# A change to a kernel

A Trainium2 kernel in raw Bass. Each change is traced through the code before it is run; then its result is given, and at the end why.

## The inputs

From the reference program:

~~~python
kernel_name = 'mk_seq_preln_d2_jaxref_r8_07df1a'
~~~

The reference program's inputs, by name, type and shape:

~~~text
L0_attn_x: float32 [4, 1024, 256]
L0_attn_W_Q: float32 [256, 256]
L0_attn_W_K: float32 [256, 256]
L0_attn_W_V: float32 [256, 256]
L0_attn_W_O: float32 [256, 256]
L0_ffn_gate_w: float32 [32, 256]
L0_ffn_gate_bias: float32 [32]
L0_ffn_fc1_w: float32 [128, 256]
L0_ffn_fc2_w: float32 [256, 128]
L0_ffn_w1: float32 [32, 128, 128]
L0_ffn_w2: float32 [32, 128, 128]
L0_ffn_shared_up_w: float32 [512, 256]
L0_ffn_shared_down_w: float32 [256, 512]
L1_attn_slope_rate: float32 [16, 1, 1]
L1_attn_w_qkv: float32 [256, 6144]
L1_attn_w_gate: float32 [256, 2048]
L1_attn_w_out: float32 [2048, 256]
L1_attn_rms_weight: float32 [2048]
L1_ffn_gate_weight: float32 [128, 256]
L1_ffn_gate_up_proj: float32 [48, 192, 256]
L1_ffn_down_proj: float32 [48, 256, 96]
L1_ffn_old_to_new: int32 [128]
~~~

## The kernel

This version passes the check below. Parts that the changes do not touch are left out, as marked.

~~~python
import itertools
from contextlib import ExitStack
import concourse.bass as bass
from concourse import mybir
F32 = mybir.dt.float32
F32R = mybir.dt.float32r
BF16 = mybir.dt.bfloat16
U32 = mybir.dt.uint32
I32 = mybir.dt.int32
ALU = mybir.AluOpType
ACT = mybir.ActivationFunctionType
AX = mybir.AxisListType
# ... lines 13 to 15 left out
BATCH, SEQ = 4, 1024
# ... lines 17 to 19 left out
CHUNKS = T // CHUNK
# ... lines 21 to 73 left out
def attention_inputs_phase(nc, a, x, X, raw, q_parts, k_parts, v_rows, QR, KR, V, ident, identb, mask_q):
    R, G8 = 2 * KD, CHUNKS
    with Phase(nc, "inp") as ph:
# ... lines 77 to 161 left out
        def _(act):
            act.preload_act_table(ACT.Sqrt)
            def roots(g):
                act.wait_ge(var_ready, g + 1)
                nc.scalar.activation(std[:, cols_of(g)], std[:, cols_of(g)], ACT.Sqrt).then_inc(std_ready, 1)
            def make_rows(g):
                if g >= 2:
                    act.wait_ge(transposed, g - 1)
                act.wait_ge(scale_ready, g + 1)
                for j, t in enumerate(tiles_of(g)):
                    ins = nc.scalar.activation(rows[:, g % 2, j, :], X[:, t, :], ACT.Identity,
                                               bias=shift[:, t:t + 1], scale=rstd[:, t:t + 1])
                ins.then_inc(rows_ready, 1)
# ... lines 175 to 197 left out
            roots(0)
            make_rows(0)
            roots(1)
# ... lines 201 to 203 left out
            make_rows(1)
            act.wait_ge(v_set, 1)
            for g in range(CHUNKS):
                if g + 2 < CHUNKS:
                    roots(g + 2)
# ... lines 209 to 217 left out
                if g + 2 < CHUNKS:
                    make_rows(g + 2)
# ... lines 220 to 223 left out
        def _(dve):
            def variances(g):
                if g % (XN // TPC) == 0:
                    dve.wait_ge(x_in[g // (XN // TPC)], 16)
                for t in tiles_of(g):
                    nc.vector.bn_stats(stats[:, t, :], X[:, t, :]).then_inc(stats_ready, 1)
                dve.wait_ge(stats_ready, (g + 1) * TPC)
                for t in tiles_of(g):
                    nc.vector.bn_aggr(mv[:, t, :], stats[:, t, :]).then_inc(mv_ready, 1)
                dve.wait_ge(mv_ready, (g + 1) * TPC)
                nc.vector.tensor_scalar(std[:, cols_of(g)], mv[:, cols_of(g), 1], 1.0e-5, None, ALU.add)\
                    .then_inc(var_ready, 1)
            def scales(g):
                dve.wait_ge(std_ready, g + 1)
                nc.vector.reciprocal(rstd[:, cols_of(g)], std[:, cols_of(g)]).then_inc(rstd_ready, 1)
                dve.wait_ge(rstd_ready, g + 1)
                nc.vector.scalar_tensor_tensor(shift[:, cols_of(g)], mv[:, cols_of(g), 0], -1.0, rstd[:, cols_of(g)],
                                               ALU.mult, ALU.mult).then_inc(scale_ready, 1)
# ... lines 242 to 253 left out
            variances(0)
            scales(0)
            variances(1)
            scales(1)
# ... lines 258 to 260 left out
            variances(2)
            for g in range(CHUNKS):
                if g + 2 < CHUNKS:
                    scales(g + 2)
                if g + 1 < CHUNKS:
                    make_low(g + 1)
                for r in range(R):
                    remainder(g, r)
                    if r == 1 and g + 3 < CHUNKS:
                        variances(g + 3)
# ... lines 271 to 315 left out
def score_phase(nc, q_parts, k_parts, v_rows, max_rows, QR, KR, V, AO, ident, identb, mask_q, slope, decays, kdec,
# ... lines 317 to 360 left out
    with Phase(nc, "score") as ph:
# ... lines 362 to 558 left out
        def _(act):
            act.preload_act_table(ACT.Exp)
# ... lines 561 to 651 left out
EXPERTS, LAT, INTER, SHARED = 32, 128, 128, 512
# ... lines 653 to 656 left out
def front_phase(nc, a, AO, X, LH, LL, first_w, roots, ident, out, odd, rows):
# ... lines 658 to 662 left out
    with Phase(nc, "front") as ph:
# ... lines 664 to 732 left out
        def _(sp):
# ... lines 734 to 750 left out
            for c in range(CHUNKS):
                sp.wait_ge(act_ro, c + 1)
                sp.dma_start(roots[c], rootT[:, c % 2]).then_inc(stored[c % 2], 16)
# ... lines 754 to 887 left out
        def _(act):
# ... lines 889 to 914 left out
            def normalise(g):
                act.wait_ge(var_ready, g + 1)
                nc.scalar.activation(std[:], std[:], ACT.Sqrt).then_inc(std_ready, 1)
# ... lines 918 to 931 left out
            def square_roots(b):
                act.wait_ge(positive, b + 1)
                nc.scalar.activation(root[:], root[:], ACT.Sqrt).then_inc(rooted, 1)
# ... lines 935 to 978 left out
        def _(dve):
# ... lines 980 to 1000 left out
            def variances(g):
                if g >= 1:
                    dve.wait_ge(lines_ready, g)
                for t in range(TPC):
                    dve.wait_ge(dve_p, tile(g, t) + 1)
                    nc.vector.bn_stats(stats[:, t, :], X[:, tile(g, t), :]).then_inc(stats_ready, 1)
                for t in range(TPC):
                    dve.wait_ge(stats_ready, tile(g, t) + 1)
                    nc.vector.bn_aggr(mv[:, t, :], stats[:, t, :]).then_inc(mv_ready, 1)
                dve.wait_ge(mv_ready, tile(g, TPC))
                ts(std[:], mv[:, :, 1], 1.0e-5, None, ALU.add).then_inc(var_ready, 1)
            def scales(g):
                dve.wait_ge(std_ready, g + 1)
                nc.vector.reciprocal(rstd[:], std[:]).then_inc(rstd_ready, 1)
                dve.wait_ge(rstd_ready, g + 1)
                nc.vector.scalar_tensor_tensor(shift[:], mv[:, :, 0], -1.0, rstd[:], ALU.mult, ALU.mult)\
                    .then_inc(scale_ready, 1)
# ... lines 1018 to 1076 left out
            for i in range(CHUNKS + 1):
# ... lines 1078 to 1092 left out
                if at_a is not None:
                    add_projection(at_a)
                    variances(at_a)
# ... lines 1096 to 1101 left out
                if at_a is not None:
                    scales(at_a)
# ... lines 1104 to 1123 left out
WG = 8
def experts_phase(nc, X, LH, LL, roots, views, wraw, fc2, W1H, W1L, W2H, W2L):
# ... lines 1126 to 1131 left out
    with Phase(nc, "experts") as ph:
# ... lines 1133 to 1157 left out
        def _(sp):
            def load(g, q):
                src = roots[bass.ds(g, 1), q * QE:(q + 1) * QE, :].rearrange("o e n -> o (e n)")
# ... lines 1161 to 1351 left out
def latent_moe_layer(nc, a, X, AO, held, ident, out, odd, rows):
    with ExitStack() as c:
        LH = c.enter_context(nc.sbuf_tensor("B_LH", [P, T], F32R))
        LL = c.enter_context(nc.sbuf_tensor("B_LL", [P, T], F32R))
        wraw = c.enter_context(nc.sbuf_tensor("B_wraw", [P, 2, 2, WG, P], F32))
        fc2 = c.enter_context(nc.sbuf_tensor("B_fc2", [P, D], F32))
        roots = nc.dram_tensor("B_roots", (CHUNKS, EXPERTS, CHUNK), F32, kind="Internal").ap()
        views = (a["L0_ffn_w1"].rearrange("e l i -> l e i"), a["L0_ffn_w2"].rearrange("e i l -> i e l"))
        first = [(wraw[:, 0, w], views[w][:, 0:WG, :]) for w in range(2)]
        first += [(fc2[:], a["L0_ffn_fc2_w"])]
        front_phase(nc, a, AO, X, LH, LL, first, roots, ident, out, odd, rows)
# ... lines 1363 to 1365 left out
        experts_phase(nc, X, LH, LL, roots, views, wraw, fc2, W1H, W1L, W2H, W2L)
def linear_attention_phase(nc, X, XH, XL, ident, raw, wo_raw, dec_in, w_qkv, w_gate, w_out, rms_w, decays, kdec, bdec,
                           acc, rs, x_rows, x_first, later):
    H, DH, BLK = LH, 128, LBLK
    NBLK = SEQ // BLK
    HD = H * DH
    B4 = BATCH
    with Phase(nc, "lin") as ph:
# ... lines 1374 to 1381 left out
        o2sum = ph.sb("o2sum", [P, NBLK, B4, BLK])
# ... lines 1383 to 1424 left out
        xh = XH[:].rearrange("p k (b c l) -> p k b c l", b=B4, c=NBLK)
        xl = XL[:].rearrange("p k (b c l) -> p k b c l", b=B4, c=NBLK)
        acc_v = acc[:].rearrange("p (b c) n -> p b c n", b=B4)
        x_v = X[:].rearrange("p (b c) n -> p b c n", b=B4)
        EARLY = 2
        rows = x_first.rearrange("p (u b) n -> p u b n", b=B4)
        RUNS_OF = ((0, EARLY), (EARLY, NBLK))
# ... lines 1432 to 1435 left out
        HP, TURNS = H // 2, 2 * NBLK
        LAST = NBLK - 1
# ... lines 1438 to 1440 left out
        def after(c, j):
            return (c, 1) if j == 0 else ((c + 1) % NBLK, 0)
# ... lines 1443 to 1445 left out
        def _(sp):
# ... lines 1447 to 1458 left out
            for c in range(NBLK):
                sp.dma_start(to_rows[c], x_v[:, :, c, :]).then_inc(saved_first if c < EARLY else saved_rest, 16)
# ... lines 1461 to 1475 left out
            def head_pair(g, following):
                for c, j in itertools.product(range(NBLK), range(2)):
# ... lines 1478 to 1489 left out
            sp.wait_ge(saved_first, 16 * EARLY)
            sp.wait_ge(saved_rest, 16 * (NBLK - EARLY))
            sp.wait_ge(pe_t, KD * NBLK)
# ... lines 1493 to 1502 left out
            sp.wait_ge(k_in[0], 16 * QUADS * (HP * LAST + 2))
            sp.wait_ge(k_out[1], 16 * (HP * LAST + 1))
            sp.wait_ge(k_in[1], 16 * QUADS * (HP * LAST + 1))
        @block.gpsimd
        def _(pool):
            nc.gpsimd.memset(o2sum[:], 0.0).then_inc(sum_set, 1)
            pool.wait_ge(sum_set, 1)
            give_credit(pool, pool_qd, pool_sum)
            with pool.Fori(0, HP) as g:
                for c, j in itertools.product(range(NBLK), range(2)):
                    i = g * TURNS + 2 * c + j
                    pool.wait_ge(act_q, done(i))
                    pool.wait_ge(pe_o, done(i - 1))
                    if c == 0:
                        pool.wait_ge(dec_ready, g + 1)
                    nc.gpsimd.tensor_tensor(qd[:], qT[:, j],
                                            dec[:, j, 0:1, :].to_broadcast([P, B4, BLK]), ALU.mult).then_inc(pool_qd, 1)
                    pool.wait_ge(act_sq, done(i))
                    pool.wait_ge(pool_sum, done(i - 1))
                    nc.gpsimd.tensor_tensor(o2sum[:, c], o2sum[:, c], o2[:], ALU.add).then_inc(pool_sum, 1)
        @block.scalar
        def _(act):
            act.preload_act_table(ACT.Sqrt)
            give_credit(act, act_q, act_k, act_v, act_g, act_sq, act_goh)
            def roots(run):
                cols = slice(RUNS_OF[run][0] * B4, RUNS_OF[run][1] * B4)
                act.wait_ge(var_ready, run + 1)
                nc.scalar.activation(std[:, cols], std[:, cols], ACT.Sqrt).then_inc(std_ready, 1)
            def make_rows(c):
                act.wait_ge(scale_ready, 1 if c < EARLY else 2)
                if c >= 2:
                    act.wait_ge(pe_t, KD * (c - 1))
                for b in range(B4):
                    t = c * B4 + b
                    ins = nc.scalar.activation(rows[:, c % 2, b], x_v[:, b, c, :], ACT.Identity, bias=shift[:, t:t + 1],
                                               scale=rstd[:, t:t + 1])
                ins.then_inc(rows_ready, 1)
            def high(c, k):
                act.wait_ge(pe_t, KD * c + k + 1)
                nc.scalar.activation(xh[:, k, :, c, :], turned_rows(c, k), ACT.Copy).then_inc(act_xh, 1)
            def weights_high(load):
                act.wait_ge(w_in, (load + 1) * 64)
                act.wait_ge(pe_g, done(load * TURNS - 1))
                act.wait_ge(pe_v, done(load * TURNS - 1))
                for pair in PARTS:
                    nc.scalar.activation(WH[:, pair], raw[:, pair], ACT.Copy).then_inc(wh_ready, 1)
            def queries(n, u):
                act.wait_ge(pe_out1, done(n - 2))
                act.wait_ge(pool_qd, done(n - 2))
                act.wait_ge(pe_q, done(n))
                nc.scalar.activation(qT[:, u], PJ[:, 0], ACT.Silu).then_inc(act_q, 1)
            def keys(n, u):
                act.wait_ge(pe_k, done(n))
                nc.scalar.activation(kT[:, u], PJ[:, 1], ACT.Silu).then_inc(act_k, 1)
            def qk(n, u):
                queries(n, u)
                keys(n, u)
            def values(m, slot, half):
                act.wait_ge(pe_v, done(m))
                nc.scalar.activation(v[:, slot, 2 * half:2 * half + 2, :], VP[:], ACT.Silu).then_inc(act_v, 1)
            def gates(n, u):
                act.wait_ge(dve_go, done(n - 2))
                act.wait_ge(pe_g, done(n))
                nc.scalar.activation(gT[:, u], PJ[:, 0], ACT.Tanh, scale=0.5).then_inc(act_g, 1)
            def square(i):
                act.wait_ge(dve_go, done(i))
                act.wait_ge(pool_sum, done(i - 1))
                nc.scalar.activation(o2[:], O[:], ACT.Square).then_inc(act_sq, 1)
            def gated_high(i):
                act.wait_ge(pe_out1, done(i - 1))
                act.wait_ge(dve_go, done(i))
                nc.scalar.activation(goh[:], go[:], ACT.Copy).then_inc(act_goh, 1)
            roots(0)
            make_rows(0)
            weights_high(0)
            act.preload_act_table(ACT.Silu)
            for k in range(KD):
                high(0, k)
            make_rows(1)
            qk(0, 0)
# ... lines 1583 to 1602 stand in the diff
                        queries(i + 1, 1)
                        gated_high(i)
                        keys(i + 1, 1)
                        square(i)
                        gates(i + 1, 1)
                    elif c < LAST:
                        qk(i + 1, 1 - j)
                        gated_high(i)
                        square(i)
                        values(g * TURNS + 2 * (c + 1) + j, (c + 1) % 2, j)
                        gates(i + 1, 1 - j)
                    else:
                        weights_high(g + 1)
                        gated_high(i)
                        square(i)
                        qk(i + 1, 0)
# ... lines 1619 to 1624 stand in the diff
            act.wait_ge(mean_ready, 1)
            nc.scalar.activation(rs[:], rs[:], ACT.Sqrt).then_inc(root_ready, 1)
        @block.tensor
        def _(pe):
            give_credit(pe, pe_q, pe_k, pe_v, pe_g, pe_s, pe_o, pe_kv, pe_out0, pe_out1)
            def project(bank, w, c, j, sem):
                n = 0
                for a, x in ((WH, xh), (WH, xl), (WL, xh)):
                    for k in range(KD):
                        ins = nc.tensor.matmul(PJ[:, bank], a[:, w, k, j * DH:(j + 1) * DH], x[:, k, :, c, :],
                                               start=(n == 0), stop=(n == 3 * KD - 1))
                        n += 1
                ins.then_inc(sem, 1)
            def project_q(n, c, j, load):
                if (c, j) == (0, 0):
                    pe.wait_ge(wl_ready, 2 * load + 1)
                pe.wait_ge(act_g, done(n - 1))
                project(0, Q, c, j, pe_q)
            def project_k(n, c, j):
                pe.wait_ge(act_k, done(n - 1))
                project(1, K, c, j, pe_k)
            def project_qk(n, c, j, load):
                project_q(n, c, j, load)
                project_k(n, c, j)
            def project_g(n, c, j):
                pe.wait_ge(act_q, done(n))
                project(0, G, c, j, pe_g)
            def project_v(m, c, half, load):
                if c == 0:
                    pe.wait_ge(wl_ready, 2 * load + 2)
                pe.wait_ge(act_v, done(m - 1))
                for b in range(2):
                    n = 0
                    for x, a in ((xh, WH), (xl, WH), (xh, WL)):
                        for k in range(KD):
                            ins = nc.tensor.matmul(VP[:, b, :], x[:, k, 2 * half + b, c, :], a[:, V, k, :],
                                                   start=(n == 0), stop=(n == 3 * KD - 1))
                            n += 1
                ins.then_inc(pe_v, 1)
            def output(i, g, j):
                pe.wait_ge(dve_gol, done(i))
                pe.wait_ge(wo_ready, 2 * g + j + 1)
                for half in range(2):
                    pe.wait_ge(dve_acc[half], done(i - 1))
                    for b in range(2):
                        for n, (x, w) in enumerate(((goh, WOH), (goh, WOL), (gol, WOH))):
                            ins = nc.tensor.matmul(OUT[:, half, b, :], x[:, 2 * half + b, :], w[:, j],
                                                   start=(n == 0), stop=(n == 2))
                    ins.then_inc(pe_out[half], 1)
            def turn_rows(c, k):
                pe.wait_ge(rows_ready, c + 1)
                if c:
                    pe.wait_ge(dve_sd, done(2 * (c - 1)))
                    pe.wait_ge(dve_xl, KD * c + k)
                to = turned_rows(c, k)
                for b in range(B4):
                    ins = nc.tensor.transpose(to[:, b, :], rows[:, c % 2, b, k * P:(k + 1) * P], ident[:])
                ins.then_inc(pe_t, 1)
            for k in range(KD):
                turn_rows(0, k)
            pe.wait_ge(dve_xl, KD)
            project_qk(0, 0, 0, 0)
            project_v(0, 0, 0, 0)
            project_g(0, 0, 0)
            project_v(1, 0, 1, 0)
            def head_pair(g, first):
                for c, j in itertools.product(range(NBLK), range(2)):
                    i = g * TURNS + 2 * c + j
                    turning = first and j == 0 and c < LAST
                    if first and j == 1 and c < LAST:
                        pe.wait_ge(dve_xl, KD * (c + 2))
                    pe.wait_ge(act_k, done(i))
                    pe.wait_ge(dve_sd, done(i - 1))
                    for b in range(B4):
                        ins = nc.tensor.matmul(S[:, b, :], kT[:, j, b, :], qT[:, j, b, :], start=True, stop=True)
                    ins.then_inc(pe_s, 1)
                    if c < LAST:
                        project_qk(i + 1, c + j, 1 - j, g)
                        if turning:
                            turn_rows(c + 1, 0)
# ... lines 1705 to 1710 left out
                    pe.wait_ge(act_v, done(g * TURNS + 2 * c + 1))
                    pe.wait_ge(dve_sd, done(i))
                    pe.wait_ge(pool_qd, done(i))
                    pe.wait_ge(act_sq, done(i - 1))
                    for b in range(B4):
                        ins = nc.tensor.matmul(O[:, b, :], v[:, c % 2, b, j * DH:(j + 1) * DH], sd[:, b, :],
                                               start=True, stop=(c == 0))
                        if c:
                            ins = nc.tensor.matmul(O[:, b, :], kv[:, j, b, :], qd[:, b, :], start=False, stop=True)
                    ins.then_inc(pe_o, 1)
                    if c < LAST:
                        if (c, j) != (0, 0):
                            pe.wait_ge(dve_kv, g * STATES + 2 * c + j)
                        pe.wait_ge(dve_kd, done(g * STATES + 2 * c + j))
                        for b in range(B4):
                            ins = nc.tensor.matmul(KT[:, b, :], kd[:, b, :], v[:, c % 2, b, j * DH:(j + 1) * DH],
                                                   start=True, stop=True)
                        ins.then_inc(pe_kv, 1)
                        if turning:
                            turn_rows(c + 1, 1)
                            project_g(i + 1, c, 1)
                            output(i, g, 0)
                            pe.wait_ge(dve_xl, KD * (c + 2))
                            project_v(g * TURNS + 2 * (c + 1), c + 1, 0, g)
                        else:
                            project_v(g * TURNS + 2 * (c + 1) + j, c + 1, j, g)
                            project_g(i + 1, c + j, 1 - j)
                            output(i, g, j)
                    elif j == 0:
                        project_k(i + 1, c, 1)
                        project_g(i + 1, c, 1)
                    else:
                        project_qk(i + 1, 0, 0, g + 1)
                        project_v(i + 1, 0, 0, g + 1)
                        output(i, g, j)
                        project_g(i + 1, 0, 0)
                        project_v(i + 2, 0, 1, g + 1)
            head_pair(0, True)
            with pe.Fori(1, HP) as g:
                head_pair(g, False)
            pe.wait_ge(memsets, 1)
            pe.wait_ge(pool_sum, done(H * NBLK - 1))
            pe.wait_ge(act_v, done(H * NBLK + 1))
            VS = VP[:].rearrange("p b l -> p (b l)")
            for b in range(B4):
                for c in range(NBLK):
                    t = b * NBLK + c
                    ins = nc.tensor.matmul(VS[:, t:t + 1], o2sum[:, c, b, :], ones[:, 0:1], start=True, stop=True)
            ins.then_inc(pe_sum, 1)
        @block.vector
        def _(dve):
            nc.vector.memset(ones[:], 1.0).then_inc(memsets, 1)
            dve.wait_ge(rms_in, 16)
            give_credit(dve, dve_sd, dve_kd, dve_go, dve_gol, dve_acc0, dve_acc1)
            def weights_low(load, part):
                dve.wait_ge(wh_ready, 2 * load + part + 1)
                pair = PARTS[part]
                nc.vector.tensor_tensor(WL[:, pair], raw[:, pair], WH[:, pair].bitcast(F32), ALU.subtract)\
                    .then_inc(wl_ready, 1)
            def weights_out(load, heads):
                dve.wait_ge(wo_in, (load + 1) * 16)
                for j in range(2):
                    n = 2 * load + j + 1
                    nc.vector.tensor_scalar(WO[:, j], wo_raw[:, j], rms[:, heads[j]], 0.5, ALU.mult, ALU.mult)\
                        .then_inc(wo_scaled, 1)
                    dve.wait_ge(wo_scaled, n)
                    nc.vector.tensor_scalar(WOH[:, j], WO[:, j], 1.0, None, ALU.mult).then_inc(woh_ready, 1)
                    dve.wait_ge(woh_ready, n)
                    nc.vector.tensor_tensor(WOL[:, j], WO[:, j], WOH[:, j].bitcast(F32), ALU.subtract)\
                        .then_inc(wo_ready, 1)
            def add_output(i, c, new=False):
                if new:
                    dve.wait_ge(saved_first, 16 * EARLY)
                    if c >= EARLY:
                        dve.wait_ge(saved_rest, 16 * (NBLK - EARLY))
                for half in range(2):
                    dve.wait_ge(pe_out[half], done(i))
                    dve.wait_ge(dve_acc[half], done(i - 1))
                    dst = acc_v[:, 2 * half:2 * half + 2, c, :]
                    if new:
# ... lines 1791 to 1801 stand in the diff
                cols = slice(blocks[0] * B4, (blocks[-1] + 1) * B4)
                dve.wait_ge(mv_ready, cols.stop)
                nc.vector.tensor_scalar(std[:, cols], mv[:, cols, 1], 1.0e-5, None, ALU.add).then_inc(var_ready, 1)
            def scales(run):
                cols = slice(RUNS_OF[run][0] * B4, RUNS_OF[run][1] * B4)
                dve.wait_ge(std_ready, run + 1)
                nc.vector.reciprocal(rstd[:, cols], std[:, cols]).then_inc(rstd_ready, 1)
                dve.wait_ge(rstd_ready, run + 1)
                nc.vector.scalar_tensor_tensor(shift[:, cols], mv[:, cols, 0], -1.0, rstd[:, cols], ALU.mult, ALU.mult)\
                    .then_inc(scale_ready, 1)
            def low(c, k):
                dve.wait_ge(act_xh, KD * c + k + 1)
                nc.vector.tensor_tensor(xl[:, k, :, c, :], turned_rows(c, k), xh[:, k, :, c, :].bitcast(F32), ALU.subtract)\
                    .then_inc(dve_xl, 1)
            def key_blocks(i, g, c, j):
                dve.wait_ge(k_out[j], 16 * (g * LAST + c + 1))
# ... lines 1818 to 1833 stand in the diff
                    i, h = g * TURNS + 2 * c + j, g * 2 + j
                    turning = first and j == 0 and c < LAST
                    if (c, j) == (0, 0):
                        dve.wait_ge(pool_qd, done(i - 1))
                        dve.wait_ge(dve_sd, done(i - 1))
                        dve.wait_ge(dec_loaded, (g + 1) * 16)
                        nc.vector.tensor_scalar(dec[:], dec_in[:], 1.0, None, ALU.mult).then_inc(dec_ready, 1)
                        dve.wait_ge(dec_ready, g + 1)
                    dve.wait_ge(pe_s, done(i))
# ... lines 1843 to 1848 stand in the diff
                            dve.wait_ge(pe_kv, done(g * STATES + 2 * c + j - 1))
                        nc.vector.tensor_scalar(kd[:], krow[:, j], kdec[:, bass.ds(h, 1)], None, ALU.mult)\
                            .then_inc(dve_kd, 1)
                    c1, j1 = after(c, j)
                    if c1 < LAST and (c, j) != (LAST, 1):
# ... lines 1854 to 1859 stand in the diff
                    dve.wait_ge(pe_o, done(i))
                    dve.wait_ge(act_g, done(i))
                    dve.wait_ge(dve_gol, done(i - 1))
                    nc.vector.scalar_tensor_tensor(go[:], gT[:, j], 1.0, O[:], ALU.add, ALU.mult)\
                        .then_inc(dve_go, 1)
                    if c < LAST:
                        dve.wait_ge(pe_kv, done(g * STATES + 2 * c + j))
                        if c == 0:
                            nc.vector.tensor_copy(kv[:, j], KT[:]).then_inc(dve_kv, 1)
                        else:
                            dve.wait_ge(dve_kv, g * STATES + 2 * (c - 1) + j + 1)
                            nc.vector.scalar_tensor_tensor(kv[:, j], kv[:, j], bdec[:, bass.ds(h, 1)], KT[:],
                                                           ALU.mult, ALU.add).then_inc(dve_kv, 1)
                    if (c, j) == (LAST, 1):
                        add_output(i - 1, c, new=first)
                    if turning:
                        low(c + 1, 1)
                    dve.wait_ge(act_goh, done(i))
                    dve.wait_ge(pe_out1, done(i - 1))
                    nc.vector.tensor_tensor(gol[:], go[:], goh[:].bitcast(F32), ALU.subtract).then_inc(dve_gol, 1)
                    if (c, j) == (LAST, 1):
# ... lines 1881 to 1886 stand in the diff
            with dve.Fori(1, HP) as g:
                head_pair(g, False)
            dve.wait_ge(pe_sum, 1)
            nc.vector.tensor_scalar(rs[:], VP[:].rearrange("p b l -> p (b l)")[:, 0:TILES], 1.0 / HD, 1.0e-6,
                                    ALU.mult, ALU.add).then_inc(mean_ready, 1)
            dve.wait_ge(root_ready, 1)
            nc.vector.reciprocal(rs[:], rs[:])
def linear_attention_layer(nc, a, X, ident, decays, kdec, bdec, acc, rs, gate, o2n, x_rows, x_first):
    with ExitStack() as c:
        XH = c.enter_context(nc.sbuf_tensor("C_XH", [P, KD, T], F32R))
        XL = c.enter_context(nc.sbuf_tensor("C_XL", [P, KD, T], F32R))
        raw = c.enter_context(nc.sbuf_tensor("C_w", [P, 4, KD, 2 * P], F32))
        wo_raw = c.enter_context(nc.sbuf_tensor("C_w_out", [P, 2, D], F32))
        dec_in = c.enter_context(nc.sbuf_tensor("C_dec", [P, 2, 2, LBLK], F32))
        w_qkv, w_gate, w_out = a["L1_attn_w_qkv"], a["L1_attn_w_gate"], a["L1_attn_w_out"]
        later = [(gate[:], a["L1_ffn_gate_weight"].rearrange("(k p) n -> p k n", p=P)),
                 (o2n[:], a["L1_ffn_old_to_new"].rearrange("(p o) -> p o", o=1))]
        linear_attention_phase(nc, X, XH, XL, ident, raw, wo_raw, dec_in, w_qkv, w_gate, w_out,
                               a["L1_attn_rms_weight"], decays, kdec, bdec, acc, rs, x_rows, x_first, later)
KEPT, OLD, WIDTH, CAP, TOP_D = 48, 128, 96, 96, 8
BLANKS = (T + 96) // 96
ROW = D + KEPT
SLOTS = 8
JOINS = 4
def ranking_phase(nc, raw, o2n, x_rows, x_first, acc, rs, ident, rows, out, idx):
    HI, LO = CAP // 8, 8
    EG = KEPT // 8
    COLS = TPC * KEPT
    ROUND = 1.5 * 2 ** 23
    TAKEN = -3.0e38
    with Phase(nc, "rank") as ph:
        x_rest = ph.sb("x_rest", [P, TILES - RT, D])
        stats = ph.sb("stats", [P, TILES, 6])
        mv = ph.sb("mv", [P, TILES, 2])
        std = ph.sb("std", [P, TILES])
        rstd = ph.sb("rstd", [P, TILES])
        shift = ph.sb("shift", [P, TILES])
        lines = ph.sb("lines", [P, 2, TPC, D])
        XH = ph.sb("XH", [P, 2, KD, CHUNK], F32R)
        XL = ph.sb("XL", [P, 2, KD, CHUNK], F32R)
        cols_i = ph.sb("cols_i", [P, KEPT], I32)
        cols = ph.sb("cols", [P, KEPT])
        known = ph.sb("known", [P, 1])
        perm = ph.sb("perm", [P, KEPT])
        GT = ph.sb("GT", [P, KD, P])
        GH = ph.sb("GH", [P, KD, KEPT], F32R)
        GL = ph.sb("GL", [P, KD, KEPT], F32R)
        ones = ph.sb("ones", [P, P])
        absent = ph.sb("absent", [KEPT, 1])
        pen = ph.sb("pen", [KEPT, 1])
        lt = ph.sb("lt", [KEPT, CHUNK])
        eighths = ph.sb("eighths", [P, P], BF16)
        below = ph.sb("below", [P, P], BF16)
        place_i = ph.sb("place_i", [P, 1], I32)
        place = ph.sb("place", [P, 1])
        spare_i = ph.sb("spare_i", [CAP, 1], I32)
        spare = ph.sb("spare", [CAP, 1])
        step_i = ph.sb("step_i", [P, 1, HI, 8], I32)
        step_no = ph.sb("step_no", [P, 1, HI, 8], BF16)
        same_lo = ph.sb("same_lo", [CAP, 8])
        same_hi = ph.sb("same_hi", [CAP, HI])
        top = ph.sb("top", [P, TILES, 8])
        ntop = ph.sb("ntop", [P, TILES])
        left = ph.sb("left", [P, TPC, KEPT])
        sel = ph.sb("sel", [P, 2, TPC, KEPT], BF16)
        ex = ph.sb("ex", [P, 2, TPC, KEPT])
        es = ph.sb("es", [P, 3, TPC, KEPT])
        total = ph.sb("total", [P, 2, TPC, 1])
        w = ph.sb("w", [P, TILES, KEPT])
        tally = ph.sb("tally", [P, 3, KEPT], BF16)
        before = ph.sb("before", [P, 2, KEPT], BF16)
        u = ph.sb("u", [P, 2, COLS])
        t2 = ph.sb("t2", [P, COLS])
        hi = ph.sb("hi", [P, 2, COLS], BF16)
        lo = ph.sb("lo", [P, 2, COLS], BF16)
        A = ph.sb("A", [P, 3, TPC * EG, HI, 8], BF16)
        B = ph.sb("B", [P, 2, LO, COLS], BF16)
        BB = ph.sb("BB", [P, 3, 2 * LO, COLS], BF16)
        picked = ph.sb("picked", [CAP, EG * 2 * LO, 8])
        parts = ph.sb("parts", [CAP, EG, 2, LO])
# ... lines 1967 to 1991 left out
        def run_of(g):
            return [r for r, (first, _) in enumerate(VARY) if first == g]
# ... lines 1994 to 2162 left out
        def _(act):
            act.wait_ge(pe_gt, 1)
            nc.scalar.activation(GT[:].rearrange("p k n -> p (k n)"), tr[:, 0, 0:KD * P], ACT.Copy).then_inc(act_gt, 1)
            def roots(run):
                part = slice(VARY[run][0] * TPC, VARY[run][1] * TPC)
                act.wait_ge(var_ready, run + 1)
                nc.scalar.activation(std[:, part], std[:, part], ACT.Sqrt).then_inc(std_ready, 1)
            def make_lines(g):
                for run in run_of(g):
                    act.wait_ge(scale_ready, run + 1)
# ... lines 2173 to 2180 left out
            roots(0)
# ... lines 2182 to 2184 left out
            for i in range(STEPS):
                for run in run_of(i + 1):
                    roots(run)
# ... lines 2188 to 2227 left out
        def _(dve):
            tt, ts = nc.vector.tensor_tensor, nc.vector.tensor_scalar
            def statistics(g):
# ... lines 2231 to 2243 left out
                for run, (first, end) in enumerate(VARY):
                    if g + 1 == end:
                        dve.wait_ge(mv_ready, end * TPC)
                        part = slice(first * TPC, end * TPC)
                        ts(std[:, part], mv[:, part, 1], 1.0e-5, None, ALU.add).then_inc(var_ready, 1)
            def scales(run):
                part = slice(VARY[run][0] * TPC, VARY[run][1] * TPC)
                dve.wait_ge(std_ready, run + 1)
                nc.vector.reciprocal(rstd[:, part], std[:, part]).then_inc(rstd_ready, 1)
                dve.wait_ge(rstd_ready, run + 1)
                nc.vector.scalar_tensor_tensor(shift[:, part], mv[:, part, 0], -1.0, rstd[:, part],
                                               ALU.mult, ALU.mult).then_inc(scale_ready, 1)
# ... lines 2256 to 2264 left out
            scales(0)
# ... lines 2266 to 2286 left out
            for i in range(STEPS):
                for run in run_of(i + 1):
                    scales(run)
# ... lines 2290 to 2366 left out
def kept_experts_phase(nc, a, rows, out, odd, idx, ident):
# ... lines 2368 to 2370 left out
    with Phase(nc, "kept") as ph:
# ... lines 2372 to 2386 left out
        sums = (out, odd)
# ... lines 2388 to 2400 left out
        def _(pool):
# ... lines 2402 to 2406 left out
            def scatter(e):
                pool.wait_ge(dve_y, done(e))
                nc.gpsimd.indirect_dma_start(out=sums[e % 2],
# ... lines 2410 to 2475 left out
        def _(act):
            act.preload_act_table(ACT.Silu)
            give_credit(act, act_x, act_g)
            with act.Fori(0, KEPT // S) as i:
                for u in range(S):
# ... lines 2481 to 2487 left out
                    nc.scalar.activation(sg[:, b], GP[:, b, 0:CAP], ACT.Silu).then_inc(act_g, 1)
# ... lines 2489 to 2505 left out
def build_program(nc, a, out):
    x = a["L0_attn_x"].rearrange("b s d -> (b s) d")
    with ExitStack() as ctx:
# ... lines 2509 to 2517 left out
        odd = nc.dram_tensor("odd_sums", (T + SPARE, D), F32, kind="Internal").ap()
# ... lines 2519 to 2552 left out
~~~

## The check

Each version is built for the chip and then run in the instruction-level simulator with its race detector on. The run must end, and the outputs must be finite and agree with the reference within bounds. A version can fail by a data race, a semaphore race, a deadlock, NaN or inf, wrong values, a read of memory that it has not written, or a refusal by the build. The simulator fills memory that was never written with NaN and refuses most reads of bytes that still belong to an earlier tile.

## Change 1, to the kernel above

~~~diff
--- before.py
+++ after.py
@@ -1583,20 +1583,19 @@
             values(0, 0, 0)
             gates(0, 0)
             values(1, 0, 1)
-            act.preload_act_table(ACT.Sqrt)
-            roots(1)
-            act.preload_act_table(ACT.Silu)
             def head_pair(g, first):
                 for c, j in itertools.product(range(NBLK), range(2)):
                     i = g * TURNS + 2 * c + j
                     if first and j == 0 and c < LAST:
+                        if c == 1:
+                            make_rows(2)
                         qk(i + 1, 1)
                         high(c + 1, 0)
                         gated_high(i)
                         square(i)
                         high(c + 1, 1)
                         gates(i + 1, 1)
-                        if c + 2 < NBLK:
+                        if 1 <= c < NBLK - 2:
                             make_rows(c + 2)
                         values(g * TURNS + 2 * (c + 1), (c + 1) % 2, 0)
                     elif (c, j) == (LAST, 0):
@@ -1619,6 +1618,10 @@
                         values(i + 1, 0, 0)
                         gates(i + 1, 0)
                         values(i + 2, 0, 1)
+                    if first and (c, j) == (0, 1):
+                        act.preload_act_table(ACT.Sqrt)
+                        roots(1)
+                        act.preload_act_table(ACT.Silu)
             head_pair(0, True)
             with act.Fori(1, HP) as g:
                 head_pair(g, False)
@@ -1791,11 +1794,12 @@
                         nc.vector.tensor_copy(dst, OUT[:, half]).then_inc(dve_acc[half], 1)
                     else:
                         nc.vector.tensor_tensor(dst, OUT[:, half], dst, ALU.add).then_inc(dve_acc[half], 1)
-            def variances(run):
-                blocks = range(*RUNS_OF[run])
+            def sums(blocks):
                 for c in blocks:
                     for b in range(B4):
                         nc.vector.bn_stats(stats[:, c * B4 + b, :], x_v[:, b, c, :]).then_inc(stats_ready, 1)
+            def variances(run):
+                blocks = range(*RUNS_OF[run])
                 dve.wait_ge(stats_ready, B4 * (blocks[-1] + 1))
                 for t in range(blocks[0] * B4, (blocks[-1] + 1) * B4):
                     nc.vector.bn_aggr(mv[:, t, :], stats[:, t, :]).then_inc(mv_ready, 1)
@@ -1818,16 +1822,15 @@
                 dve.wait_ge(act_k, done(i))
                 nc.vector.transpose(kblk[:, j].rearrange("p b l -> p (b l)"), kT[:, j].rearrange("p b l -> p (b l)"))\
                     .then_inc(dve_kblk, 1)
+            sums(range(EARLY))
             variances(0)
             scales(0)
             weights_low(0, 0)
             for k in range(KD):
                 low(0, k)
             weights_low(0, 1)
+            key_blocks(0, 0, 0, 0)
             weights_out(0, (slice(0, 1), slice(1, 2)))
-            variances(1)
-            key_blocks(0, 0, 0, 0)
-            scales(1)
             dve.wait_ge(memsets, 1)
             def head_pair(g, first):
                 for c, j in itertools.product(range(NBLK), range(2)):
@@ -1843,6 +1846,8 @@
                     dve.wait_ge(pe_o, done(i - 1))
                     nc.vector.tensor_tensor(sd[:], S[:], dec[:, j, 1:2, :].to_broadcast([P, B4, BLK]),
                                             ALU.mult).then_inc(dve_sd, 1)
+                    if first and (c, j) == (1, 0):
+                        scales(1)
                     if c < LAST:
                         dve.wait_ge(k_in[j], 16 * QUADS * (g * LAST + c + 2))
                         if (c, j) != (0, 0):
@@ -1854,6 +1859,10 @@
                         key_blocks(i + 1, g, c1, j1)
                     if turning:
                         low(c + 1, 0)
+                    if first and (c, j) == (0, 0):
+                        sums((2,))
+                    if first and (c, j) == (0, 1):
+                        sums((5,))
                     if (c, j) == (LAST, 1):
                         weights_low(g + 1, 0)
                         weights_low(g + 1, 1)
@@ -1881,6 +1890,10 @@
                         key_blocks(i + 1, g + 1, 0, 0)
                     if (c, j) != (LAST, 0):
                         add_output(i, c, new=first and j == 0)
+                    if first and c == 0:
+                        sums(range(3, 5) if j == 0 else range(6, 8))
+                        if j:
+                            variances(1)
                     if (c, j) == (LAST, 1):
                         weights_out(g + 1, [bass.ds((h + 1 + k) % H, 1) for k in range(2)])
             head_pair(0, True)
~~~

### Trace

1. Hunks in order, all in `linear_attention_phase`.
 - ACT prologue: the Sqrt preload, `roots(1)` and the Silu preload are removed.
 - ACT `head_pair`: `make_rows(2)` moves from the end of (0,0) to the start of (1,0). The later guard becomes `1 <= c < NBLK - 2`. This touches `rows`, `rows_ready` and `scale_ready`.
 - ACT end of turn: `roots(1)` with its two preloads runs after (0,1), touching `std`, `var_ready` and `std_ready`.
 - DVE `variances` splits into `sums(blocks)` and the rest, touching `stats` and `stats_ready`.
 - DVE prologue: `sums(range(EARLY))` is added, `key_blocks(0,0,0,0)` goes ahead of `weights_out`, and `variances(1)` and `scales(1)` leave.
 - DVE `head_pair`: `scales(1)` goes after `sd` at (1,0). `sums` of 2, 5, 3–4 and 6–7, then `variances(1)`, are spread over (0,0) and (0,1).

2. Sizes. Literal block numbers up to 7 require NBLK = 8. `LBLK` is left out. One O tile `[P, B4, BLK]`, with the `DH = 128` column block, and a transpose written as `to[:, b, :]` from a 128-partition `rows` block both fit BLK = 128, giving 1024/128 = 8. ACT calls `high(c+1, 0)` and `high(c+1, 1)` for each block, so KD = 2.

3. Are all stats written before `bn_aggr` reads them? Prologue `sums(range(2))` makes 8 increments, and `variances(0)` waits for `B4 * (1 + 1)` = 8. Then (0,0) adds block 2 (12) and blocks 3, 4 (20). Turn (0,1) adds block 5 (24) and blocks 6, 7 (32). `variances(1)` waits for `B4 * (7 + 1)` = 32. The order 2, 3, 4, 5, 6, 7 covers each block once. All increments come from the one DVE queue, and only the full total is waited for, so the wait has one meaning. `mv_ready` goes 8, then 8 + 24 = 32 = `cols.stop` (8·4).

4. Can X have been overwritten before a later `sums` or `make_rows` reads it? The first `add_output` waits on `saved_first` and `saved_rest`, which count stores of `x_v`, so `acc` may well be X's memory. Its write is `acc_v[:, ..., c, :]`, block c only. At (0,0) and (0,1) that is block 0, while the deferred sums read blocks 2–7. For ACT, `make_rows(2)` reads block 2, and the first write there is `add_output(4, 2, new)`. That waits on `pe_out` of turn 4. PE reaches output 4 only after `turn_rows(2, ·)` at (1,0), which waits `rows_ready >= 3`, raised by the last activation of `make_rows(2)`. The strict FIFO of ACT completes the four activations under that one increment, as the phase already uses it. Block 3 follows the same way at (2,0). No overwrite precedes a read.

5. Does `roots(1)` deadlock after (0,1)? It waits `var_ready >= 2`, raised by `variances(1)` at the end of DVE's (0,1). DVE there needs:
 - `key_blocks(2, …)`, waiting `act_k` done(2): keys(2) is in ACT's `qk(2, 0)` at (0,1), before `roots(1)`;
 - `act_g` done(1): gates(1,1) at ACT's (0,0);
 - `act_goh` done(1): `gated_high(1)` at ACT's (0,1), earlier;
 - `pe_out` done(1) in `add_output(1, 0)`.
 PE's output(1) stands behind `project_v(3, 1, 1, 0)`, which needs `act_v` done(2) (values(2) at ACT's (0,0)), and `project_g(2, 1, 0)`, which needs `act_q` done(2) (in `qk(2, 0)`). It also needs `wo_ready >= 2` from the prologue's `weights_out`, and `dve_gol` done(1), which DVE issues just before. None of these needs anything of ACT after `gates(2, 0)`. `gates(2, 0)` itself waits `pe_g` done(2) and `dve_go` done(0), both reached. The wait ends.

6. Does `make_rows(2)` deadlock at the head of (1,0)? It waits `scale_ready >= 2` and `pe_t >= KD*1` = 2 (block 0, turned in the PE prologue). `scales(1)` comes after DVE's `sd` of i = 2, which needs `pe_s` done(2) and `pe_o` done(1). PE's S for i = 2 waits `act_k` done(2) (ACT's (0,1)) and `dve_sd` done(1). `pe_o` done(1) needs `act_sq` done(0), `act_v` done(1) and `pool_qd` done(1); the last needs `act_q` done(1) and earlier PE output. `scales(1)` then waits `std_ready >= 2`, which `roots(1)` has raised ahead of `make_rows(2)` on ACT. DVE's `key_blocks(3, …)`, which needs keys(3) from after `make_rows(2)`, stands after `scales(1)` in the DVE order. Placed there, the circle stays open.

7. PE at (1,0): S(2), `project_qk(3, 1, 1, 0)`, then `turn_rows(2, 0)`, which needs `rows_ready >= 3`. `project_q(3)` needs `act_g` done(2), before `roots(1)`; `project_k(3)` needs `act_k` done(2). ACT after `make_rows(2)` runs `qk(3, 1)`, then `high(2, 0)`. PE provides both in that order.

8. Slots of `rows`: `make_rows(2)` uses slot 0 and needs block 0 transposed (`pe_t >= 2`). `make_rows(3)`, end of ACT's (1,0), uses slot 1 and waits `pe_t >= 4`, so block 1 is turned, which happened at (0,0). A middle trip, c = 3, makes block 5 with `pe_t >= 8`. The last, c = 5, makes block 7. Blocks 2..7 are each produced once, and `rows_ready` reaches 8 for `turn_rows(7, ·)`'s `c + 1`. Turn (0,0) no longer makes any rows; PE there turns block 1, made in the prologue.

9. `std`, `mv`, `rstd` and `shift` for run 1 use columns 8..31, apart from run 0's 0..7. Same-engine reads: the Trainium skill's VectorE page warns that the drain does not make a read after a write safe. `variances(1)` waits `mv_ready` before reading `mv`; `scales` waits `rstd_ready` before reading `rstd`; ACT waits `var_ready`, and DVE waits `std_ready`. Each pair has its own wait.

10. `key_blocks(0,0,0,0)` ahead of `weights_out`: it waits `act_k` done(0). ACT's `qk(0, 0)` needs PE's `project_qk(0,…)`, which needs `wl_ready >= 1` and `dve_xl >= 2`; both are raised before. ACT's `make_rows(1)` just before needs only `scale_ready >= 1`. Its `k_out` wait is met by left-out lines; the call already stood ahead of the main loop. `weights_out` is still ahead of DVE's first turn, and PE's early projections do not use `wo_ready`.

11. Tables: `roots(1)` stands between preloads of Sqrt and Silu, so `head_pair(0)` continues, and the `Fori` starts, with Silu requested as before. A load placed in between costs time only. `sums` is defined inside the DVE function before its first call. Operands of `bn_stats`, `bn_aggr` and the scale operations are unchanged and in SBUF, so no new PSUM bank is touched.

12. Weighing: the riskiest new dependency is ACT holding at `make_rows(2)` for DVE's `scales(1)`. It closes because `scales(1)` stands right after `sd` at (1,0), ahead of `key_blocks(3)`, and `sd`'s inputs come from ACT work before `roots(1)`. The block coverage in step 3 and the overwrite order in step 4 also hold. What remains open is only unprinted SP and PSUM mapping lines, which the diff leaves alone. The forecast is a pass.

Verdict before the run: it passes the check (chance of passing: 89 in 100).

### Result

The version passed the check. It also gave the right result on a Trainium2 chip.

## Why change 1 passed

A near version deadlocked:

~~~text
DeadlockException: Deadlock detected!
simulate(): machine quiescent with 9 timeline(s) still parked — deadlock:
  Core 0: ACT waits for DVE, DVE waits for ACT.
  The program has branches, so an instruction said to be still to come may never run.
  Core 0: ACT is stuck at I-15405 (EventSemaphore, just before kernel.py:1537): lin_scale_ready (Sem145) is 1 and must be >= 2. DVE I-18871 (TensorScalarPtr, kernel.py:1814) would add 1, but comes 2 instructions after I-18867, where DVE is stuck.
[cut]
~~~

From that version to this one:

~~~diff
--- before.py
+++ after.py
@@ -1847,4 +1847,6 @@
                     nc.vector.tensor_tensor(sd[:], S[:], dec[:, j, 1:2, :].to_broadcast([P, B4, BLK]),
                                             ALU.mult).then_inc(dve_sd, 1)
+                    if first and (c, j) == (1, 0):
+                        scales(1)
                     if c < LAST:
                         dve.wait_ge(k_in[j], 16 * QUADS * (g * LAST + c + 2))
@@ -1856,6 +1858,4 @@
                     if c1 < LAST and (c, j) != (LAST, 1):
                         key_blocks(i + 1, g, c1, j1)
-                    if first and (c, j) == (1, 0):
-                        scales(1)
                     if turning:
                         low(c + 1, 0)
~~~

The easiest place to break is the new dependency at turn (1,0). `make_rows(2)` now stands ahead of `qk(i + 1, 1)` on ACT and waits `act.wait_ge(scale_ready, 1 if c < EARLY else 2)`. DVE raises the second count in `scales(1)`. In the same turn DVE also runs `key_blocks(i + 1, g, c1, j1)`, which waits `act_k` done(3). `keys(3)` comes from that `qk`, behind `make_rows(2)`.

The line that keeps it right is `scales(1)` directly after `sd`, ahead of `key_blocks`. The `sd` inputs, `pe_s` done(2) and `pe_o` done(1), rest on ACT work that precedes `roots(1)`, and `roots(1)` raises `std_ready` before `make_rows(2)`.

The near version had `scales(1)` after `key_blocks`. Its message shows ACT held because `lin_scale_ready` is 1 and must be >= 2, with DVE's I-18871 still 2 instructions beyond I-18867, where DVE is stuck. The wait of I-18867 is cut off, but the message says that DVE waits for ACT. Of the waits that the near version puts between `sd` and `scales(1)`, only the `act_k` wait of `key_blocks` is ACT's to raise.

The rule, from code and message, is that two in-order queues must not each hold, behind its wait for the other, the very increment that the other's wait needs. The Trainium skill's PSUM page states strict FIFO for ScalarE and VectorE.

The trace in hindsight. Step 6 decided it, placing `scales(1)` ahead of `key_blocks(3, …)`; this is the same order the near version lacks.

Step 4 is false in "The first `add_output` waits on `saved_first` and `saved_rest`". For c = 0 only `saved_first` is waited for, at 16·2 = 32; `saved_rest`, at 16·6 = 96, joins from c = 2. Its conclusion survives, since each call writes block c only.

Step 3's "only the full total is waited for" holds for the total issued by each wait: `variances(0)` waits at 8 of the final 32, when only 8 have been issued.

Step 2 inferred NBLK, BLK and KD, and step 10 left `k_out` to unprinted lines. The passing run settles that `k_out` doubt for the simulator, and the separate chip run gave the right result.

To carry over. When work is deferred into a pipelined turn and another engine now waits for it there, list the waits that stand ahead of the deferred increment on its own queue and check that none needs work queued behind the new wait.
